# A change to a kernel

A Trainium2 kernel in raw Bass. Each change is traced through the code before it is run; then its result is given, and at the end why.

## The inputs

From the reference program:

~~~python
kernel_name = 'mk_gnn_resnorm_d1_gnn_r64_a16d61'
_drawn_inputs = setup_inputs
def setup_inputs(seed: int=0):
    np.random.seed(seed)
    _w = jnp.asarray
    def _rec_inputs():
        import jax
        import jax.numpy as jnp
        _gk = jax.random.key(seed)
        x = -0.0003713 + 1 * jax.random.normal(jax.random.fold_in(_gk, 1), (50000, 256), jnp.float32)
        _s = jax.random.randint(jax.random.fold_in(_gk, 2), (12500,), 0, 50000, jnp.int32)
        _d = jax.random.randint(jax.random.fold_in(_gk, 3), (12500,), 0, 50000, jnp.int32)
        _loop = jnp.arange(50000, dtype=jnp.int32)
        src = jnp.concatenate([_s, _d, _loop])
        dst = jnp.concatenate([_d, _s, _loop])
        _o = jnp.argsort(dst, stable=True)
        src = src[_o]
        dst = dst[_o]
        return (x, src, dst)
    x, src, dst = _rec_inputs()
    def _L0_gnn_setup():
        import jax, jax.numpy as jnp
        import numpy as np
        N_NODES = 50000
        def _gcn_layer(h_in, W, b, src, dst, norm_edge, n_nodes):
            h = h_in @ W
            msg = h[src] * norm_edge[:, None]
            agg = jax.ops.segment_sum(msg, dst, num_segments=n_nodes)
            return agg + b
        key = jax.random.key(seed)
        ks = jax.random.split(key, 8)
        n, c_in, c_out = (N_NODES, 256, 256)
        hid = 2 * c_out
        E = 12500
        x = jax.random.normal(ks[0], (n, c_in), dtype=jnp.float32)
        edge_index = jax.random.randint(ks[1], (2, E), 0, n, dtype=jnp.int64)
        def glorot(k, fan_in, fan_out):
            s = jnp.sqrt(6.0 / (fan_in + fan_out)).astype(jnp.float32)
            return jax.random.uniform(k, (fan_in, fan_out), jnp.float32, -s, s)
        return {'x': x, 'edge_index': edge_index, 'W1': glorot(ks[2], c_in, hid), 'b1': jnp.zeros((hid,), jnp.float32), 'W2': glorot(ks[3], hid, hid), 'b2': jnp.zeros((hid,), jnp.float32), 'W3': glorot(ks[4], hid, c_out), 'b3': jnp.zeros((c_out,), jnp.float32)}
    _L0_gnn_all = _L0_gnn_setup()
    _L0_gnn_in = {k: v for k, v in _L0_gnn_all.items() if k in ('W1', 'b1', 'W2', 'b2', 'W3', 'b3')}
    del _L0_gnn_all
    return {'x': x, 'src': src, 'dst': dst, 'L0_gnn_W1': _L0_gnn_in['W1'], 'L0_gnn_b1': _L0_gnn_in['b1'], 'L0_gnn_W2': _L0_gnn_in['W2'], 'L0_gnn_b2': _L0_gnn_in['b2'], 'L0_gnn_W3': _L0_gnn_in['W3'], 'L0_gnn_b3': _L0_gnn_in['b3']}
def setup_inputs(seed=0):
    import zlib
    import numpy as np
    out = dict(_drawn_inputs(seed))
    spreads = {'L0_gnn_b1': (0.0, 0.1), 'L0_gnn_b2': (0.0, 0.1), 'L0_gnn_b3': (0.0, 0.1)}
    factors = {}
    for name, (base, spread) in spreads.items():
        noise = np.random.default_rng([zlib.crc32(name.encode()), seed]).standard_normal(out[name].shape)
        drawn = base * np.exp(spread * noise) if base else spread * noise
        out[name] = jnp.asarray(drawn.astype(out[name].dtype))
    for name, factor in factors.items():
        out[name] = (out[name] * factor).astype(out[name].dtype)
    return out
~~~

## The kernel

This version passes the check below. Parts that the changes do not touch are left out, as marked.

~~~python
from contextlib import ExitStack
import concourse.bass as bass
from concourse import mybir
ALU = mybir.AluOpType
ACT = mybir.ActivationFunctionType
AX = mybir.AxisListType
F32 = mybir.dt.float32
F32R = mybir.dt.float32r
BF16 = mybir.dt.bfloat16
I32 = mybir.dt.int32
P = 128
TS = 4
BLK = 250
WIN = 2 * BLK
SLOTS = 128
ROUNDS = 14
RELBIT = 16
CHUNK = 125
EPS = 1e-5
FAR = 1000000.0
def gnn_kernel(nc, x, src, dst, W1, b1, W2, b2, W3, b3, out):
    N, C = x.shape
    E = src.shape[0]
    H = W1.shape[1]
    NS = -(-N // (TS * P))
    NT = NS * TS
    NP = NT * P
    NB = E // BLK
    NCH = E // CHUNK
    KC, KH = C // P, H // P
    TAIL = N - (NS - 1) * TS * P
    TF, TR = TAIL // P, TAIL % P
    assert E % BLK == 0 and E % CHUNK == 0 and N < 1 << RELBIT and NS <= P
    assert TR % 16 == 0 and TR and H == 512 and C == 256
    def dram(name, shape, dt=F32):
        return nc.dram_tensor(name, shape, dt, kind="Internal").ap()
    h1_table = dram("h1_table", (NP, H))
    z_table = dram("z_table", (NP, C))
    dinv_table = dram("dinv_table", (NP, 1))
    weight_table = dram("weight_table", (NP, 1))
    count_table = dram("count_table", (NP, 1))
    sum_table = dram("sum_table", (NP, H))
    sum_half = sum_table.rearrange("n (a c) -> (n a) c", a=H // C)[0:NP, :]
    top = ExitStack()
    def sb(ctx, name, shape, dt=F32):
        return ctx.enter_context(nc.sbuf_tensor(name, shape, dt))
    def ps(ctx, name, shape, dt=F32):
        return ctx.enter_context(nc.psum_tensor(name, shape, dt))
    def sem(name):
        return top.enter_context(nc.semaphore(name))
    with top:
# ... lines 52 to 57 left out
        ident = sb(top, "ident", [P, P])
        iota_free = sb(top, "iota_free", [P, P])
        iota_part = sb(top, "iota_part", [P, 1])
# ... lines 61 to 66 left out
        general_flag = sb(top, "general_flag", [P, 1], I32)
        own_factor = sb(top, "own_factor", [P, 1])
        eps_col = sb(top, "eps_col", [P, 1])
        def make_slots():
            with ExitStack() as ctx:
# ... lines 72 to 117 left out
                def _(sp):
                    with nc.allow_non_contiguous_dma(reason="the first edge of each block"):
                        sp.dma_start(first_i[:], dst.rearrange("(o b k) -> o b k", o=1, k=BLK)[:, :, 0]).then_inc(first_loaded, 16)
                    sp.dma_start(stage1[:], W1.rearrange("(k p) n -> p k n", p=P)).then_inc(weights_loaded, 16)
                    sp.dma_start(stage[:], W2.rearrange("(k p) n -> p k n", p=P)).then_inc(weights_loaded, 16)
                    sp.dma_start(stage3[:], W3.rearrange("(k p) n -> p k n", p=P)).then_inc(weights_loaded, 16)
                    sp.dma_start(b3_all[:], b3.rearrange("(o n) -> o n", o=1).to_broadcast([P, C])).then_inc(weights_loaded, 16)
                    sp.wait_ge(zeros_ready, 1)
                    for row in (0, 32):
                        for n, b in enumerate((b1, b2)):
                            sp.dma_start(bias_f[row:row + 1, n, :], b.rearrange("(o n) -> o n", o=1)).then_inc(bias_loaded, 16)
                @block.gpsimd
                def _(pool):
                    pool.iota(node0[:], [[P, TS]], base=0, channel_multiplier=TS * P, allow_small_or_imprecise_dtypes=True)
                    pool.iota(iota_free[:], [[1, P]], base=0, channel_multiplier=0, allow_small_or_imprecise_dtypes=True)
                    pool.iota(iota_part[:], [[0, 1]], base=0, channel_multiplier=1, allow_small_or_imprecise_dtypes=True)
                    pool.iota(node_id[:], [[P, NT]], base=0, channel_multiplier=1,
                              allow_small_or_imprecise_dtypes=True).then_inc(iotas_ready, 1)
                    pool.memset(win_dst_i[:], 0)
                    pool.memset(win_src_i[:], 0).then_inc(iotas_ready, 1)
                    pool.wait_ge(iotas_ready, 2)
                    pool.wait_ge(blocks_ready, 1)
                    for edges, window, done in ((dst, win_dst_i, dst_windows), (src, win_src_i, src_windows)):
                        blocks = edges.rearrange("(b k) -> b k", k=BLK)
                        for g in range(TS):
                            for h in range(2):
                                pool.indirect_dma_start(
                                    window[0:NS, g, h * BLK:(h + 1) * BLK], None, blocks,
                                    bass.IndirectOffsetOnAxis(ap=block_i[0:NS, h, g:g + 1], axis=0),
                                    bounds_check=NB - 1, oob_is_err=False).then_inc(done, 16)
                @block.scalar
                def _(act):
                    act.wait_ge(weights_loaded, 64)
                    act.activation(w1[0][:], stage1[:], ACT.Copy)
                    act.activation(w2[0][:], stage[:], ACT.Copy)
                    act.activation(w3[0][:], stage3[:], ACT.Copy).then_inc(halves_ready, 1)
                    act.wait_ge(bias_loaded, 64)
                    act.activation(bias12[:], bias_f[:], ACT.Copy).then_inc(halves_ready, 1)
                    act.wait_ge(zeros_ready, 3)
                    act.activation(ones_rows[:], rows_f[:], ACT.Copy)
                @block.tensor
                def _(pe):
                    pe.wait_ge(first_ready, 1)
                    pe.matmul(ps_first[:], ones_f[0:1, :], first_f[:], start=True, stop=True).then_inc(first_spread, 1)
                    pe.wait_ge(stats_ready, 1)
                    pe.matmul(ps_stats[:], ones_f[:], stats[:], start=True, stop=True).then_inc(stats_summed, 1)
                    pe.wait_ge(keys_ready, 1)
                    for g in range(TS):
                        last = pe.transpose(ps_keys[:, g, :], slot_key[0:NS, g, :], ident[0:NS, 0:NS])
                    last.then_inc(keys_turned, 1)
                @block.vector
                def _(dve):
                    count = [0]
                    def link(ins):
                        count[0] += 1
                        ins.then_inc(prep_chain, 1)
                        dve.wait_ge(prep_chain, count[0])
                    dve.memset(bias_f[:], 0.0).then_inc(zeros_ready, 1)
                    dve.memset(eps_col[:], EPS)
# ... lines 177 to 252 left out
        def make_degrees():
            with ExitStack() as ctx:
# ... lines 255 to 272 left out
                def _(sp):
                    sp.wait_ge(counted_zeroed, 1)
                    general = sp.value_load(general_flag[0:1, 0:1], min_val=0, max_val=1)
                    with sp.If(general == 1):
                        sp.dma_start(counted[0:NS], count_table.rearrange("(s g p) o -> s g (p o)", g=TS, p=P)).then_inc(general_loaded, 16)
                        sp.wait_ge(general_loaded, 16)
                    sp.sem_inc(counts_present, 1)
                    sp.wait_ge(dinv_copied, 2)
                    for k, table in enumerate((dinv_table, weight_table)):
                        sp.dma_start(table.rearrange("(s g p) o -> s g (p o)", g=TS, p=P), turned[0:NS, k]).then_inc(tables_stored, 16)
                    sp.wait_ge(tables_stored, 32)
                @block.vector
                def _(dve):
                    count = [0]
                    def link(ins):
                        count[0] += 1
                        ins.then_inc(degree_chain, 1)
                        dve.wait_ge(degree_chain, count[0])
                    dve.memset(counted[:], 0.0).then_inc(counted_zeroed, 1)
                    dve.memset(ones_b[:], 1.0).then_inc(ones_b_ready, 1)
                    link(dve.tensor_scalar(own_factor[:], fast[:, 0:1], 1.0, None, ALU.add))
                    def hot(sup, q):
                        dve.tensor_tensor(
                            one_hot[:, q], iota_free[:].rearrange("p (o n) -> p o n", o=1).to_broadcast([P, TS, P]),
                            slot_rel[:, bass.ts(sup, TS)].rearrange("p (g o) -> p g o", o=1).to_broadcast([P, TS, P]),
                            ALU.is_equal).then_inc(hot_ready, 1)
                    hot(0, 0)
                    hot(1, 1)
                    with dve.Fori(1, NS // 2) as i:
                        for q in range(2):
                            dve.wait_ge(tiles_counted, 2 * i + q - 1)
                            hot(2 * i + q, q)
                    dve.wait_ge(tiles_counted, NS)
                    link(dve.tensor_scalar(degree[:], ps_count[:], fast[:, 0:1], own_factor[:], ALU.mult, ALU.add))
                    dve.wait_ge(general_turned, 1)
                    link(dve.scalar_tensor_tensor(degree[:].rearrange("p (s g) -> p g s", g=TS), ps_general[:, :, 0:NS], fast[:, 1:2],
                                                  degree[:].rearrange("p (s g) -> p g s", g=TS), ALU.mult, ALU.add))
                    dve.sem_inc(degree_ready, 1)
                    dve.wait_ge(root_ready, 1)
                    link(dve.reciprocal(dinv[:], root[:]))
                    link(dve.tensor_scalar(self23[:], dinv[:], own_factor[:], None, ALU.mult))
                    link(dve.tensor_tensor(self1[:], self23[:], dinv[:], ALU.mult))
                    link(dve.tensor_scalar(weight[:], dinv[:], fast[:, 0:1], fast[:, 1:2], ALU.mult, ALU.add))
                    dve.sem_inc(dinv_ready, 1)
                    dve.wait_ge(dinv_turned, 1)
                    dve.tensor_copy(turned[0:NS, 0], ps_dinv[0:NS]).then_inc(dinv_copied, 1)
                    dve.tensor_copy(turned[0:NS, 1], ps_weight[0:NS]).then_inc(dinv_copied, 1)
                @block.scalar
                def _(act):
                    act.wait_ge(degree_ready, 1)
                    act.activation(root[:], degree[:], ACT.Sqrt).then_inc(root_ready, 1)
                @block.tensor
                def _(pe):
                    pe.wait_ge(ones_b_ready, 1)
                    with pe.Fori(0, NS // 2) as i:
                        for q in range(2):
                            pe.wait_ge(hot_ready, 2 * i + q + 1)
                            for g in range(TS):
                                last = pe.matmul(ps_count[:, bass.ds(2 * TS * i + TS * q + g, 1)], one_hot[:, q, g, :], ones_b[:],
                                                 start=True, stop=True)
                            last.then_inc(tiles_counted, 1)
                    pe.wait_ge(counts_present, 1)
                    for g in range(TS):
                        last = pe.transpose(ps_general[:, g, 0:NS], counted[0:NS, g, :], ident[0:NS, 0:NS])
                    last.then_inc(general_turned, 1)
                    pe.wait_ge(dinv_ready, 1)
                    for g in range(TS):
                        pe.transpose(ps_dinv[0:NS, g, :], dinv[:].rearrange("p (s g) -> p g s", g=TS)[:, g, :], ident[:])
                        last = pe.transpose(ps_weight[0:NS, g, :], weight[:].rearrange("p (s g) -> p g s", g=TS)[:, g, :], ident[:])
                    last.then_inc(dinv_turned, 1)
        def loops(body):
            supers = body // TS
            def exists(i, k):
                return not isinstance(i, int) or 0 <= body * i + k < NT
            def follows(i, k, n):
                return not isinstance(i, int) or body * i + k >= n
            def tile_loop(engine, step, ahead=0, behind=0):
                plain, end = 2 if behind else 1, (NT - ahead) // body
                for k in range(-ahead, 0):
                    step(0, k)
                for m in range(plain * body):
                    step(m // body, m % body)
                with engine.Fori(plain, end) as i:
                    for k in range(body):
                        step(i, k)
                for m in range(end * body, NT + behind):
                    step(end, m - end * body)
            def super_loop(engine, step, plain=1):
                end = (NS - 1) // supers
                for n in range(plain * supers):
                    step(n // supers, n % supers)
                with engine.Fori(plain, end) as i:
                    for j in range(supers):
                        step(i, j)
                for n in range(end * supers, NS):
                    step(end, n - end * supers)
            return exists, follows, tile_loop, super_loop
        def super_rows(table, s):
            return table[bass.ds(s * TS * P, TS * P), :].rearrange("(j p) c -> p j c", p=P)
        LAST = (NS - 1) * TS * P
        def load_tail(sp, buffer, table, loaded, tail_loaded):
            sp.dma_start(buffer[0:TR, TF, :], table[LAST + TF * P:N, :]).then_inc(tail_loaded, 16)
            sp.wait_ge(tail_loaded, 16)
            sp.dma_start(buffer[:, 0:TF, :], table[LAST:LAST + TF * P, :].rearrange("(j p) c -> p j c", p=P)).then_inc(loaded, 16)
        def layer1():
            body, RS = 16, 16 // TS
            exists, follows, tile_loop, super_loop = loops(body)
            with ExitStack() as ctx:
                x_in = sb(ctx, "x_in", [P, RS, TS, C])
                slot_rows = sb(ctx, "slot_rows", [P, RS, TS, C])
                slot_weight = sb(ctx, "slot_weight", [P, RS, TS])
                index = sb(ctx, "index", [P, RS, TS], I32)
                pick = sb(ctx, "pick", [P, 4, P])
                scaled = sb(ctx, "scaled", [P, 2, C])
                mixed = sb(ctx, "mixed", [P, 2, C])
                turned_hi = sb(ctx, "turned_hi", [P, 2, KC, P], F32R)
                turned_lo = sb(ctx, "turned_lo", [P, 2, KC, P], F32R)
                dinv_super = sb(ctx, "dinv_super", [P, RS, TS])
                h1_out = sb(ctx, "h1_out", [P, RS, TS, H])
                ps_sum = ps(ctx, "ps_sum", [P, 2, 512])
                ps_turn = ps(ctx, "ps_turn", [P, 2, 512])
                ps_h = ps(ctx, "ps_h", [P, 2, H])
                x_loaded = [sem(f"x_loaded_{j}") for j in range(RS)]
                x_tail_loaded = sem("x_tail_loaded")
                rows_gathered = [sem(f"rows_gathered_{k}") for k in range(body)]
                h1_stored = [sem(f"h1_stored_{j}") for j in range(RS)]
                buffer_free = sem("buffer_free")
                index_ready, buffers_zeroed, pick_ready = sem("index_ready"), sem("buffers_zeroed"), sem("pick_ready")
                sum_ready, scaled_ready, mixed_ready = sem("sum_ready"), sem("scaled_ready"), sem("mixed_ready")
                turn_ready, hi_ready, lo_ready = sem("turn_ready"), sem("hi_ready"), sem("lo_ready")
                product_ready, h1_ready = sem("product_ready"), sem("h1_ready")
                dinv_super_ready = sem("dinv_super_ready")
                block = ctx.enter_context(nc.Block())
                @block.sync
                def _(sp):
                    def step(i, j):
                        if follows(i, j * TS, body):
                            sp.wait_ge(mixed_ready, body * i + TS * (j - RS + 1))
                        if isinstance(i, int) and RS * i + j == NS - 1:
                            load_tail(sp, x_in[:, j % RS], x, x_loaded[j % RS], x_tail_loaded)
                        else:
                            sp.dma_start(x_in[:, j % RS], super_rows(x, RS * i + j)).then_inc(x_loaded[j % RS], 16)
                        if follows(i, j * TS, 2 * TS):
                            store(i, j - 2)
                    def store(i, j):
                        sp.wait_ge(h1_ready, body * i + TS * (j + 1))
                        sp.dma_start(super_rows(h1_table, RS * i + j), h1_out[:, j % RS]).then_inc(h1_stored[j % RS], 16)
                    super_loop(sp, step)
                    store(0, NS - 2)
                    store(0, NS - 1)
                    for j in range(RS):
                        sp.wait_ge(h1_stored[j], 16 * ((NS - 1 - j) // RS + 1))
                @block.gpsimd
                def _(pool):
                    general = pool.value_load(general_flag[0:1, 0:1], min_val=0, max_val=1)
                    bounds = {rows: pool.to_reg(rows - 1) for rows in (N, NP)}
                    pool.memset(slot_weight[:], 0.0)
                    pool.memset(slot_rows[:], 0.0).then_inc(buffers_zeroed, 1)
                    pool.wait_ge(buffers_zeroed, 1)
                    def gather_super(i, j, table, rows):
                        pool.wait_ge(index_ready, RS * i + j + 1)
                        for g in range(TS):
                            k = TS * j + g
                            if follows(i, k, body):
                                pool.wait_ge(sum_ready, body * i + k - body + 1)
                            pool.sem_inc(buffer_free, 1)
                            for buffer, source, n in ((slot_rows[:, j % RS, g, :], table, rows), (slot_weight[:, j % RS, g:g + 1], weight_table, NP)):
                                pool.indirect_dma_start(buffer, None, source, bass.IndirectOffsetOnAxis(ap=index[:, j % RS, g:g + 1], axis=0),
                                                        bounds_check=bounds[n], oob_is_err=False).then_inc(rows_gathered[k % body], 16)
                    def step(i, j):
                        if follows(i, j * TS, body):
                            pool.wait_ge(sum_ready, body * i + TS * (j - RS + 1))
                        pool.tensor_copy(index[:, j % RS], slot_src[:, bass.ds(body * i + TS * j, TS)]).then_inc(index_ready, 1)
                        with pool.If(general == 1):
                            gather_super(i, j, sum_half, NP)
                        with pool.Else():
                            gather_super(i, j, x, N)
                    super_loop(pool, step)
                @block.vector
                def _(dve):
                    def make_pick(i, k):
                        if not exists(i, k):
                            return
                        q, g = k // TS % RS, k % TS
                        dve.wait_ge(rows_gathered[k % body], 32 * (i + k // body + 1))
                        if follows(i, k, 4):
                            dve.wait_ge(sum_ready, body * i + k - 3)
                        dve.tensor_scalar(pick[:, k % 4], iota_free[:], slot_rel[:, bass.ds(body * i + k, 1)], slot_weight[:, q, g:g + 1],
                                          ALU.is_equal, ALU.mult).then_inc(pick_ready, 1)
                    def add_own(i, k):
                        if not exists(i, k):
                            return
                        q, g = k // TS % RS, k % TS
                        if g == 0:
                            dve.wait_ge(x_loaded[q], 16 * (i + k // body + 1))
                        dve.wait_ge(scaled_ready, body * i + k + 1)
                        if follows(i, k, 2):
                            dve.wait_ge(turn_ready, body * i + k - 1)
                        dve.scalar_tensor_tensor(mixed[:, k % 2], x_in[:, q, g], self1[:, bass.ds(body * i + k, 1)], scaled[:, k % 2],
                                                 ALU.mult, ALU.add).then_inc(mixed_ready, 1)
                    def low_half(i, k):
                        if not exists(i, k):
                            return
                        dve.wait_ge(hi_ready, body * i + k + 1)
                        dve.tensor_tensor(turned_lo[:, k % 2].rearrange("p k n -> p (k n)"), ps_turn[:, k % 2, 0:C],
                                          turned_hi[:, k % 2].rearrange("p k n -> p (k n)").bitcast(F32), ALU.subtract).then_inc(lo_ready, 1)
                    def step(i, k):
                        make_pick(i, k + 3)
                        add_own(i, k + 2)
                        low_half(i, k + 1)
                    tile_loop(dve, step, ahead=3)
                @block.scalar
                def _(act):
                    def scale_sum(i, k):
                        if not exists(i, k):
                            return
                        q, g = k // TS % RS, k % TS
                        if g == 0:
                            act.activation(dinv_super[:, q], dinv[:, bass.ds(body * i + k, TS)], ACT.Copy).then_inc(dinv_super_ready, 1)
                            act.wait_ge(dinv_super_ready, RS * i + k // TS + 1)
                        act.wait_ge(sum_ready, body * i + k + 1)
                        if follows(i, k, 2):
                            act.wait_ge(mixed_ready, body * i + k - 1)
                        act.activation(scaled[:, k % 2], ps_sum[:, k % 2, 0:C], ACT.Copy,
                                       scale=dinv_super[:, q, g:g + 1]).then_inc(scaled_ready, 1)
                    def high_half(i, k):
                        if not exists(i, k):
                            return
                        act.wait_ge(turn_ready, body * i + k + 1)
                        if follows(i, k, 2):
                            act.wait_ge(product_ready, body * i + k - 1)
                        act.activation(turned_hi[:, k % 2].rearrange("p k n -> p (k n)"), ps_turn[:, k % 2, 0:C], ACT.Copy).then_inc(hi_ready, 1)
                    def rectify(i, k):
                        if not exists(i, k):
                            return
                        q, g = k // TS % RS, k % TS
                        act.wait_ge(product_ready, body * i + k + 1)
                        if g == 0 and follows(i, k, body):
                            act.wait_ge(h1_stored[q], 16 * (i + k // body))
                        act.activation(h1_out[:, q, g], ps_h[:, k % 2], ACT.Relu, scale=dinv_super[:, q, g:g + 1]).then_inc(h1_ready, 1)
                    def step(i, k):
                        scale_sum(i, k + 2)
                        high_half(i, k + 1)
                        rectify(i, k)
                    tile_loop(act, step, ahead=2)
                @block.tensor
                def _(pe):
                    def sum_slots(i, k):
                        if not exists(i, k):
                            return
                        pe.wait_ge(pick_ready, body * i + k + 1)
                        if follows(i, k, 2):
                            pe.wait_ge(scaled_ready, body * i + k - 1)
                        pe.matmul(ps_sum[:, k % 2, 0:C], pick[:, k % 4], slot_rows[:, k // TS % RS, k % TS], start=True, stop=True).then_inc(sum_ready, 1)
                    def turn(i, k):
                        if not exists(i, k):
                            return
                        pe.wait_ge(mixed_ready, body * i + k + 1)
                        if follows(i, k, 2):
                            pe.wait_ge(lo_ready, body * i + k - 1)
                        for c in range(KC):
                            last = pe.transpose(ps_turn[:, k % 2, c * P:(c + 1) * P], mixed[:, k % 2, c * P:(c + 1) * P], ident[:])
                        last.then_inc(turn_ready, 1)
                    def product(i, k):
                        if not exists(i, k):
                            return
                        if follows(i, k, 2):
                            pe.wait_ge(h1_ready, body * i + k - 1)
                        pe.matmul(ps_h[:, k % 2], ones_rows[:, 0:P], bias12[:, 0, :], start=True, stop=False)
                        pe.wait_ge(lo_ready, body * i + k + 1)
                        for c in range(KC):
                            pe.matmul(ps_h[:, k % 2], turned_hi[:, k % 2, c], w1[0][:, c], start=False, stop=False)
                            pe.matmul(ps_h[:, k % 2], turned_hi[:, k % 2, c], w1[1][:, c], start=False, stop=False)
                            last = pe.matmul(ps_h[:, k % 2], turned_lo[:, k % 2, c], w1[0][:, c], start=False, stop=(c == KC - 1))
                        last.then_inc(product_ready, 1)
                    def step(i, k):
                        sum_slots(i, k + 2)
                        turn(i, k + 1)
                        product(i, k)
                    tile_loop(pe, step, ahead=2)
        def layer2():
            body, RS = 8, 8 // TS
            exists, follows, tile_loop, super_loop = loops(body)
            with ExitStack() as ctx:
# ... lines 557 to 587 left out
                def _(sp):
                    def step(i, j):
                        if follows(i, j * TS, body):
                            sp.wait_ge(mixed_ready, body * i + TS * (j - RS + 1))
                        sp.dma_start(h_in[:, j % RS], super_rows(h1_table, RS * i + j)).then_inc(h_loaded[j % RS], 16)
                        if follows(i, j * TS, 3 * TS):
                            store(i, j - 3)
                    def store(i, j):
                        sp.wait_ge(z_ready, body * i + TS * (j + 1))
                        sp.dma_start(super_rows(z_table, RS * i + j), z_out[:, j % RS]).then_inc(z_stored[j % RS], 16)
                    super_loop(sp, step, plain=2)
                    for s in range(NS - 3, NS):
                        store(0, s)
                    for j in range(RS):
                        sp.wait_ge(z_stored[j], 16 * ((NS - 1 - j) // RS + 1))
                @block.gpsimd
                def _(pool):
                    general = pool.value_load(general_flag[0:1, 0:1], min_val=0, max_val=1)
                    bounds = {rows: pool.to_reg(rows - 1) for rows in (N, NP)}
                    pool.memset(slot_rows[:], 0.0).then_inc(buffers_zeroed, 1)
                    pool.wait_ge(buffers_zeroed, 1)
                    def gather_super(i, j, table, rows):
                        pool.wait_ge(index_ready, RS * i + j + 1)
                        pool.sem_inc(buffer_free, 1)
                        for g in range(TS):
                            pool.indirect_dma_start(slot_rows[:, j % RS, g, :], None, table, bass.IndirectOffsetOnAxis(ap=index[:, j % RS, g:g + 1], axis=0),
                                                    bounds_check=bounds[rows], oob_is_err=False).then_inc(rows_gathered[j % RS], 16)
                    def step(i, j):
                        if follows(i, j * TS, body):
                            pool.wait_ge(slots_lo_ready, body * i + TS * (j - RS + 1))
                        pool.tensor_copy(index[:, j % RS], slot_src[:, bass.ds(body * i + TS * j, TS)]).then_inc(index_ready, 1)
                        with pool.If(general == 1):
                            gather_super(i, j, sum_table, NP)
                        with pool.Else():
                            gather_super(i, j, h1_table, N)
                    super_loop(pool, step)
# ... lines 624 to 681 left out
                def _(act):
                    def slots_high(i, k):
                        if not exists(i, k):
                            return
                        q, g = k // TS % 2, k % TS
                        if g == 0:
                            act.wait_ge(rows_gathered[q], TS * 16 * (i + k // body + 1))
                        if follows(i, k, 2):
                            act.wait_ge(sum_ready, body * i + k - 1)
                        act.activation(slots_hi[:, k % 2], slot_rows[:, q, g], ACT.Copy).then_inc(slots_hi_ready, 1)
                    def scale_sum(i, k):
                        if not exists(i, k):
                            return
                        q, g = k // TS % 2, k % TS
                        if g == 0:
                            act.activation(dinv_super[:, q], dinv[:, bass.ds(body * i + k, TS)], ACT.Copy).then_inc(dinv_super_ready, 1)
                            act.wait_ge(dinv_super_ready, 2 * i + k // TS + 1)
                        act.wait_ge(sum_ready, body * i + k + 1)
                        if follows(i, k, 2):
                            act.wait_ge(mixed_ready, body * i + k - 1)
                        act.activation(scaled[:, k % 2], ps_sum[:, k % 2], ACT.Copy,
                                       scale=dinv_super[:, q, g:g + 1]).then_inc(scaled_ready, 1)
                    def high_half(i, k):
                        if not exists(i, k):
                            return
                        q, g = k // TS % 2, k % TS
                        act.wait_ge(turn_ready, body * i + k + 1)
                        if g == 0 and follows(i, k, 2 * TS):
                            act.wait_ge(product_ready, body * i + k - TS)
                        act.activation(turned_hi[:, q, :, bass.ts(g, P)], ps_turn[:, k % 2].rearrange("p (k n) -> p k n", n=P),
                                       ACT.Copy).then_inc(hi_ready, 1)
                    def hidden_high(i, k):
                        if not exists(i, k):
                            return
                        q, f = k // TS % 2, k % TS
                        act.wait_ge(product_ready, body * i + k + 1)
                        if f == 0 and follows(i, k, 2 * TS):
                            act.wait_ge(z_product_ready, body * i + k - TS)
                        act.activation(hidden_hi[:, q, f], ps_h[:, k % 2], ACT.Relu).then_inc(hidden_hi_ready, 1)
                    def step(i, k):
                        slots_high(i, k + 3)
                        scale_sum(i, k + 2)
                        high_half(i, k + 1)
                        hidden_high(i, k - TS)
                    tile_loop(act, step, ahead=3, behind=TS)
                @block.tensor
                def _(pe):
                    def sum_slots(i, k):
# ... lines 730 to 735 left out
                        pe.matmul(ps_sum[:, k % 2], pick[:, k % 2], slots_hi[:, k % 2], start=True, stop=False)
                        pe.matmul(ps_sum[:, k % 2], pick[:, k % 2], slots_lo[:, k % 2], start=False, stop=True).then_inc(sum_ready, 1)
                    def turn(i, k):
                        if not exists(i, k):
                            return
# ... lines 741 to 774 left out
                    def step(i, k):
                        sum_slots(i, k + 2)
                        turn(i, k + 1)
                        product(i, k - TS)
                        product3(i, k - 2 * TS)
                    tile_loop(pe, step, ahead=2, behind=2 * TS)
        def layer3():
            body, RS = 16, 16 // TS
            exists, follows, tile_loop, super_loop = loops(body)
            with ExitStack() as ctx:
# ... lines 785 to 816 left out
                def _(sp):
                    def step(i, j):
                        if follows(i, j * TS, body):
                            sp.wait_ge(y_ready, body * i + TS * (j - RS + 1))
                        sp.dma_start(z_in[:, j % RS], super_rows(z_table, RS * i + j)).then_inc(z_loaded[j % RS], 16)
                        if isinstance(i, int) and RS * i + j == NS - 1:
                            load_tail(sp, x_in[:, j % RS], x, x_loaded[j % RS], x_tail_loaded)
                        else:
                            sp.dma_start(x_in[:, j % RS], super_rows(x, RS * i + j)).then_inc(x_loaded[j % RS], 16)
                        if follows(i, j * TS, body):
                            store(i, j - RS)
                    def store(i, j):
                        sp.wait_ge(out_ready, body * i + TS * (j + 1))
                        sp.dma_start(super_rows(out, RS * i + j), rows_out[:, j % RS]).then_inc(out_stored[j % RS], 16)
                    super_loop(sp, step)
                    for s in range(NS - RS, NS - 1):
                        store(0, s)
                    sp.wait_ge(out_ready, NT)
                    r = (NS - 1) % RS
                    sp.dma_start(out[LAST:LAST + TF * P, :].rearrange("(j p) c -> p j c", p=P), rows_out[:, r, 0:TF, :]).then_inc(out_stored[r], 16)
                    sp.dma_start(out[LAST + TF * P:N, :], rows_out[0:TR, r, TF, :]).then_inc(tail_stored, 16)
                    for j in range(RS):
                        sp.wait_ge(out_stored[j], 16 * ((NS - 1 - j) // RS + 1))
                    sp.wait_ge(tail_stored, 16)
                @block.gpsimd
                def _(pool):
                    general = pool.value_load(general_flag[0:1, 0:1], min_val=0, max_val=1)
                    bounds = {rows: pool.to_reg(rows - 1) for rows in (N, NP)}
                    pool.memset(slot_rows[:], 0.0).then_inc(buffers_zeroed, 1)
                    pool.wait_ge(buffers_zeroed, 1)
                    def gather_super(i, j, table, rows):
                        pool.wait_ge(index_ready, RS * i + j + 1)
                        for g in range(TS):
                            k = TS * j + g
                            if follows(i, k, body):
                                pool.wait_ge(sum_ready, body * i + k - body + 1)
                            pool.sem_inc(buffer_free, 1)
                            pool.indirect_dma_start(slot_rows[:, j % RS, g, :], None, table, bass.IndirectOffsetOnAxis(ap=index[:, j % RS, g:g + 1], axis=0),
                                                    bounds_check=bounds[rows], oob_is_err=False).then_inc(rows_gathered[k % body], 16)
                    def step(i, j):
                        if follows(i, j * TS, body):
                            pool.wait_ge(sum_ready, body * i + TS * (j - RS + 1))
                        pool.tensor_copy(index[:, j % RS], slot_src[:, bass.ds(body * i + TS * j, TS)]).then_inc(index_ready, 1)
                        with pool.If(general == 1):
                            gather_super(i, j, sum_half, NP)
                        with pool.Else():
                            gather_super(i, j, z_table, N)
                    super_loop(pool, step)
                @block.tensor
                def _(pe):
                    def step(i, k):
                        q, g = k // TS % RS, k % TS
                        if g == 0:
                            pe.wait_ge(z_loaded[q], 16 * (i + k // body + 1))
                        if follows(i, k, 4):
                            pe.wait_ge(layer_ready, body * i + k - 3)
                        pe.matmul(ps_sum[:, k % 4, 0:C], own[:], z_in[:, q, g], start=True, stop=False)
                        pe.wait_ge(rows_gathered[k % body], 16 * (i + k // body + 1))
                        pe.wait_ge(pick_ready, body * i + k + 1)
                        pe.matmul(ps_sum[:, k % 4, 0:C], pick[:, k % 4], slot_rows[:, q, g], start=False, stop=True).then_inc(sum_ready, 1)
                    pe.wait_ge(own_ready, 1)
                    tile_loop(pe, step)
                @block.vector
                def _(dve):
                    def make_pick(i, k):
                        if not exists(i, k):
                            return
                        if follows(i, k, 4):
                            dve.wait_ge(sum_ready, body * i + k - 3)
                        dve.tensor_scalar(pick[:, k % 4], iota_free[:], slot_rel[:, bass.ds(body * i + k, 1)], None,
                                          ALU.is_equal).then_inc(pick_ready, 1)
                    def add_bias(i, k):
                        if not exists(i, k):
# ... lines 890 to 893 left out
                        dve.scalar_tensor_tensor(layer[:, k % 2], ps_sum[:, k % 4, 0:C], dinv[:, bass.ds(body * i + k, 1)], b3_all[:],
                                                 ALU.mult, ALU.add).then_inc(layer_ready, 1)
                    def add_residual(i, k):
                        if not exists(i, k):
# ... lines 898 to 903 left out
                        dve.wait_ge(layer_ready, body * i + k + 1)
                        dve.scalar_tensor_tensor(y[:, q, g], layer[:, k % 2], 0.0, x_in[:, q, g], ALU.max, ALU.add).then_inc(y_ready, 1)
                    def statistics(i, k):
                        if not exists(i, k):
                            return
                        dve.wait_ge(y_ready, body * i + k + 1)
                        dve.bn_stats(halves[:, k // TS % RS, k % TS], y[:, k // TS % RS, k % TS]).then_inc(halves_ready, 1)
                    def join_parts(i, k):
# ... lines 912 to 916 left out
                        dve.tensor_tensor(twice_mean[:, q], halves[:, q, :, 1], halves[:, q, :, 4], ALU.add)
                        dve.tensor_tensor(spread[:, q], halves[:, q, :, 2], halves[:, q, :, 5], ALU.add).then_inc(parts_ready, 1)
                    def join_variance(i, k):
                        if not exists(i, k) or k % TS != TS - 1:
                            return
                        q, s = k // TS % RS, RS * i + k // TS
                        dve.wait_ge(parts_ready, 2 * s + 1)
                        dve.scalar_tensor_tensor(gap_square[:, q], gap[:, q], C / 4.0, gap[:, q], ALU.mult, ALU.mult).then_inc(parts_ready, 1)
                        dve.wait_ge(parts_ready, 2 * s + 2)
                        dve.tensor_tensor(variance[:, q], gap_square[:, q], spread[:, q], ALU.add).then_inc(variance_ready, 1)
                    def reciprocal_std(i, k):
                        if not exists(i, k) or k % TS != TS - 1:
                            return
                        q = k // TS % RS
                        dve.wait_ge(std_ready, RS * i + k // TS + 1)
                        dve.reciprocal(rstd[:, q], std[:, q]).then_inc(rstd_ready, 1)
                    def shift_of(i, k):
                        if not exists(i, k) or k % TS != TS - 1:
                            return
                        q = k // TS % RS
                        dve.wait_ge(rstd_ready, RS * i + k // TS + 1)
                        dve.scalar_tensor_tensor(shift[:, q], twice_mean[:, q], -0.5, rstd[:, q], ALU.mult, ALU.mult).then_inc(shift_ready, 1)
                    def step(i, k):
                        make_pick(i, k + 3)
                        add_bias(i, k)
                        add_residual(i, k - 1)
                        statistics(i, k - 2)
                        join_parts(i, k - 3)
                        join_variance(i, k - 3)
                        reciprocal_std(i, k - 4)
                        shift_of(i, k - 4)
                    dve.tensor_scalar(own[:], ident[:], own_factor[:], None, ALU.mult).then_inc(own_ready, 1)
                    tile_loop(dve, step, ahead=3, behind=4)
                @block.scalar
                def _(act):
                    def step(i, k):
                        if not exists(i, k) or k % TS != TS - 1:
                            return
                        q = k // TS % RS
                        act.wait_ge(variance_ready, RS * i + k // TS + 1)
                        if follows(i, k, body):
                            act.wait_ge(rstd_ready, RS * i + k // TS - RS + 1)
                        act.activation(std[:, q], variance[:, q], ACT.Sqrt, bias=eps_col[:], scale=1.0 / C).then_inc(std_ready, 1)
                        act.wait_ge(shift_ready, RS * i + k // TS + 1)
                        if follows(i, k, body):
                            act.wait_ge(out_stored[q], 16 * (i + k // body))
                        for g in range(TS):
                            act.activation(rows_out[:, q, g], y[:, q, g], ACT.Identity, bias=shift[:, q, g:g + 1],
                                           scale=rstd[:, q, g:g + 1]).then_inc(out_ready, 1)
                    tile_loop(act, step)
        make_slots()
        make_degrees()
        layer1()
        layer2()
        layer3()
_INS = ["x", "src", "dst", "L0_gnn_W1", "L0_gnn_b1", "L0_gnn_W2", "L0_gnn_b2", "L0_gnn_W3", "L0_gnn_b3"]
def kernel(**inputs):
    import numpy as np
    import concourse.bacc as bacc
    from concourse.bass_utils import run_bass_kernel_spmd
    nc = bacc.Bacc("TRN2", target_bir_lowering=False, num_devices=1)
    arrays, args = {}, []
    for name in _INS:
        a = np.ascontiguousarray(inputs[name])
        arrays[f"in_{name}"] = a
        args.append(nc.dram_tensor(f"in_{name}", a.shape, mybir.dt.from_np(a.dtype), kind="ExternalInput").ap())
    args.append(nc.dram_tensor("out_rows", inputs["x"].shape, F32, kind="ExternalOutput").ap())
    gnn_kernel(nc, *args)
    r = run_bass_kernel_spmd(nc, [arrays], core_ids=[0])
    return r.results[0]["out_rows"]
~~~

## The check

Each version is built for the chip and then run in the instruction-level simulator with its race detector on. The run must end, and the outputs must be finite and agree with the reference within bounds. A version can fail by a data race, a semaphore race, a deadlock, NaN or inf, wrong values, a read of memory that it has not written, or a refusal by the build. The simulator fills memory that was never written with NaN and refuses most reads of bytes that still belong to an earlier tile. The race detector takes semaphore waits and drains, with what follows from them, as order. Queue order serves between TensorE's matmuls and transposes, except in the row-tile case below; on another engine it does not order a compute instruction's write after an earlier compute instruction's read, whatever the distance. It also counts as data races, when nothing orders them, two engines on one PSUM bank and 32-partition quadrant, reads included; two matmuls from different row tiles of one tiling mode into one bank and quadrant; and two Pool instructions in which different Q7 cores both read or both write the same 16 partitions, the cores being counted from each operand's start partition. A wait on an engine's compute instruction covers its earlier compute instructions. Most reads of SBUF or PSUM bytes last written under another tensor's name are refused, padding included.

## Change 1, to the kernel above

~~~diff
--- before.py
+++ after.py
@@ -374,6 +374,113 @@
             sp.dma_start(buffer[0:TR, TF, :], table[LAST + TF * P:N, :]).then_inc(tail_loaded, 16)
             sp.wait_ge(tail_loaded, 16)
             sp.dma_start(buffer[:, 0:TF, :], table[LAST:LAST + TF * P, :].rearrange("(j p) c -> p j c", p=P)).then_inc(loaded, 16)
+        edges_loaded, sums_cleared, constants_ready = sem("edges_loaded"), sem("sums_cleared"), sem("constants_ready")
+        wide_ready, wide_turned, equal_ready = sem("wide_ready"), sem("wide_turned"), sem("equal_ready")
+        repeats_ready, count_ready, write_ready = sem("repeats_ready"), sem("count_ready"), sem("write_ready")
+        chunk_gathered, rows_scaled, new_ready = sem("chunk_gathered"), sem("rows_scaled"), sem("new_ready")
+        total_ready, chunk_scattered, pool_step = sem("total_ready"), sem("chunk_scattered"), sem("pool_step")
+        def general_sums(tag, turn, width, table, weighted, sums, gathers_before):
+            with ExitStack() as ctx:
+                src_all = sb(ctx, f"src_all_{tag}", [CHUNK, NCH], I32)
+                dst_all = sb(ctx, f"dst_all_{tag}", [CHUNK, NCH], I32)
+                dst_f = sb(ctx, f"dst_f_{tag}", [CHUNK, NCH])
+                zeros = sb(ctx, f"zeros_{tag}", [P, TS, width])
+                before = sb(ctx, f"before_{tag}", [CHUNK, CHUNK])
+                dst_wide = sb(ctx, f"dst_wide_{tag}", [CHUNK, CHUNK])
+                equal = sb(ctx, f"equal_{tag}", [CHUNK, CHUNK])
+                repeats = sb(ctx, f"repeats_{tag}", [CHUNK, CHUNK])
+                n_before = sb(ctx, f"n_before_{tag}", [CHUNK, 1])
+                src_col = sb(ctx, f"src_col_{tag}", [CHUNK, 1], I32)
+                dst_col = sb(ctx, f"dst_col_{tag}", [CHUNK, 1], I32)
+                write_col = sb(ctx, f"write_col_{tag}", [CHUNK, 2], I32)
+                rows = sb(ctx, f"rows_{tag}", [CHUNK, width])
+                row_weight = sb(ctx, f"row_weight_{tag}", [CHUNK, 1])
+                old = sb(ctx, f"old_{tag}", [CHUNK, width])
+                total = sb(ctx, f"total_{tag}", [CHUNK, width])
+                ps_dst = ps(ctx, f"ps_dst_{tag}", [CHUNK, CHUNK])
+                ps_new = ps(ctx, f"ps_new_{tag}", [CHUNK, width])
+                n_gathers = 1 + (table is not None) + weighted
+                chunk0 = turn * NCH
+                block = ctx.enter_context(nc.Block())
+                @block.sync
+                def _(sp):
+                    general = sp.value_load(general_flag[0:1, 0:1], min_val=0, max_val=1)
+                    with sp.If(general == 1):
+                        sp.dma_start(src_all[:], src.rearrange("(p c) -> p c", p=CHUNK)).then_inc(edges_loaded, 16)
+                        sp.dma_start(dst_all[:], dst.rearrange("(p c) -> p c", p=CHUNK)).then_inc(edges_loaded, 16)
+                        sp.wait_ge(constants_ready, 2 * turn + 1)
+                        with sp.Fori(0, NS) as s:
+                            sp.dma_start(sums[bass.ds(s * TS * P, TS * P), :].rearrange("(p j) c -> p j c", p=P), zeros[:]).then_inc(sums_cleared, 16)
+                        sp.wait_ge(sums_cleared, 16 * NS * (turn + 1))
+                @block.gpsimd
+                def _(pool):
+                    general = pool.value_load(general_flag[0:1, 0:1], min_val=0, max_val=1)
+                    bounds = {n: pool.to_reg(n - 1) for n in (N, NP)}
+                    def gather(buffer, source, n, index):
+                        pool.indirect_dma_start(buffer, None, source, bass.IndirectOffsetOnAxis(ap=index, axis=0),
+                                                bounds_check=bounds[n], oob_is_err=False).then_inc(chunk_gathered, 16)
+                    with pool.If(general == 1):
+                        pool.wait_ge(sums_cleared, 16 * NS * (turn + 1))
+                        with pool.Fori(0, NCH // 2) as i:
+                            for k in range(2):
+                                pool.wait_ge(write_ready, chunk0 + 2 * i + k + 1)
+                                pool.sem_inc(pool_step, 1)
+                                if table is not None:
+                                    gather(rows[:], table, N, src_col[:])
+                                if weighted:
+                                    gather(row_weight[:], dinv_table, NP, src_col[:])
+                                gather(old[:], sums, NP, dst_col[:])
+                                pool.wait_ge(total_ready, chunk0 + 2 * i + k + 1)
+                                pool.sem_inc(pool_step, 1)
+                                pool.indirect_dma_start(sums, bass.IndirectOffsetOnAxis(ap=write_col[:, k:k + 1], axis=0), total[:], None,
+                                                        bounds_check=bounds[NP], oob_is_err=False).then_inc(chunk_scattered, 16)
+                                pool.wait_ge(chunk_scattered, 16 * (chunk0 + 2 * i + k + 1))
+                                pool.sem_inc(pool_step, 1)
+                @block.vector
+                def _(dve):
+                    general = dve.value_load(general_flag[0:1, 0:1], min_val=0, max_val=1)
+                    with dve.If(general == 1):
+                        dve.memset(rows[:], 1.0)
+                        dve.tensor_scalar(before[:], iota_free[0:CHUNK, 0:CHUNK], iota_part[0:CHUNK, :], None, ALU.is_lt)
+                        dve.memset(zeros[:], 0.0).then_inc(constants_ready, 1)
+                        dve.wait_ge(edges_loaded, 32 * (turn + 1))
+                        dve.tensor_copy(dst_f[:], dst_all[:]).then_inc(constants_ready, 1)
+                        dve.wait_ge(constants_ready, 2 * turn + 2)
+                        with dve.Fori(0, NCH // 2) as i:
+                            for k in range(2):
+                                c = 2 * i + k
+                                this_dst = dst_f[:, bass.ds(c, 1)]
+                                dve.tensor_copy(dst_wide[:], this_dst.to_broadcast([CHUNK, CHUNK])).then_inc(wide_ready, 1)
+                                dve.tensor_copy(src_col[:], src_all[:, bass.ds(c, 1)])
+                                dve.tensor_copy(dst_col[:], dst_all[:, bass.ds(c, 1)])
+                                dve.wait_ge(wide_turned, chunk0 + c + 1)
+                                dve.tensor_scalar(equal[:], ps_dst[:], this_dst, None, ALU.is_equal).then_inc(equal_ready, 1)
+                                dve.wait_ge(equal_ready, chunk0 + c + 1)
+                                dve.tensor_tensor(repeats[:], equal[:], before[:], ALU.mult).then_inc(repeats_ready, 1)
+                                dve.wait_ge(repeats_ready, chunk0 + c + 1)
+                                dve.tensor_reduce(n_before[:], repeats[:], AX.X, ALU.add).then_inc(count_ready, 1)
+                                dve.wait_ge(count_ready, chunk0 + c + 1)
+                                dve.scalar_tensor_tensor(write_col[:, k:k + 1], n_before[:], FAR, this_dst, ALU.mult, ALU.add).then_inc(write_ready, 1)
+                                dve.wait_ge(chunk_gathered, 16 * (gathers_before + n_gathers * (c + 1)))
+                                if weighted:
+                                    dve.tensor_scalar(rows[:], rows[:], row_weight[:], None, ALU.mult).then_inc(rows_scaled, 1)
+                                dve.wait_ge(new_ready, chunk0 + c + 1)
+                                dve.tensor_tensor(total[:], ps_new[:], old[:], ALU.add).then_inc(total_ready, 1)
+                @block.tensor
+                def _(pe):
+                    general = pe.value_load(general_flag[0:1, 0:1], min_val=0, max_val=1)
+                    with pe.If(general == 1):
+                        with pe.Fori(0, NCH // 2) as i:
+                            for k in range(2):
+                                c = 2 * i + k
+                                pe.wait_ge(wide_ready, chunk0 + c + 1)
+                                pe.transpose(ps_dst[:], dst_wide[:], ident[0:CHUNK, 0:CHUNK]).then_inc(wide_turned, 1)
+                                pe.wait_ge(equal_ready, chunk0 + c + 1)
+                                if weighted:
+                                    pe.wait_ge(rows_scaled, c + 1)
+                                else:
+                                    pe.wait_ge(chunk_gathered, 16 * (gathers_before + n_gathers * (c + 1)))
+                                pe.matmul(ps_new[:], equal[:], rows[:], start=True, stop=True).then_inc(new_ready, 1)
         def layer1():
             body, RS = 16, 16 // TS
             exists, follows, tile_loop, super_loop = loops(body)
@@ -965,9 +1072,13 @@
                                            scale=rstd[:, q, g:g + 1]).then_inc(out_ready, 1)
                     tile_loop(act, step)
         make_slots()
+        general_sums("count", 0, 1, None, False, count_table, 0)
         make_degrees()
+        general_sums("one", 1, C, x, True, sum_half, NCH)
         layer1()
+        general_sums("two", 2, H, h1_table, False, sum_table, 4 * NCH)
         layer2()
+        general_sums("three", 3, C, z_table, False, sum_half, 6 * NCH)
         layer3()
 _INS = ["x", "src", "dst", "L0_gnn_W1", "L0_gnn_b1", "L0_gnn_W2", "L0_gnn_b2", "L0_gnn_W3", "L0_gnn_b3"]
 def kernel(**inputs):
~~~

### Trace

1. Hunks in order.
- Hunk 1a adds fifteen semaphores under `top`: `edges_loaded`, `sums_cleared`, `constants_ready`, `wide_ready`, `wide_turned`, `equal_ready`, `repeats_ready`, `count_ready`, `write_ready`, `chunk_gathered`, `rows_scaled`, `new_ready`, `total_ready`, `chunk_scattered`, `pool_step`.
- Hunk 1b adds `general_sums` with 17 SBUF tensors, two PSUM tensors (`ps_dst`, `ps_new`), and one Block whose SP, Pool, DVE and PE bodies sit under `If(general == 1)`.
- Hunk 2 calls it four times: "count" before `make_degrees`, "one" before `layer1`, "two" before `layer2`, "three" before `layer3`.

2. Constants. E = 12500 + 12500 + 50000 = 75000, N = 50000, NS = ceil(50000/512) = 98, NT = 392, NP = 50176, NCH = 75000/125 = 600. `NCH // 2` = 300 trips of two chunks covers all 600.

3. Which side does `general_flag` select? The drawn edges give 25000/392, about 64 non-loop edges per 128-node tile, against 8 * ROUNDS = 112 slots filled, with a spread near 8. The flag's computation is in omitted lines. The old program gives independent evidence: under flag 1, `make_degrees` loads `count_table`, and layer 1 gathers from `sum_half`. No printed line of the old program writes either table, and both are Internal DRAM. That version passes, so the flag is almost surely 0 for this input. The new If bodies are then built but not executed.

4. What does execute with flag 0? Four times, `value_load(general_flag[0:1, 0:1])` runs on SP, Pool, DVE and PE, along with two `pool.to_reg` calls. Who writes the flag first? It is allocated under `top`, and in the old code SP reads it at the start of `make_degrees` with no semaphore from `make_slots` except `counted_zeroed`, an increment of the new block. The Block boundary orders the flag's write before the read, and the first new Block stands behind that same boundary. No printed later block writes the flag, so reads by four engines do not conflict.

5. Could skipped branches leave an unskipped waiter? Waits on the new semaphores are all inside the Ifs: SP on `constants_ready` and `sums_cleared`, Pool on `sums_cleared`, `write_ready`, `total_ready` and `chunk_scattered`, DVE on `edges_loaded` and others, PE on `wide_ready`, `equal_ready`, `rows_scaled` or `chunk_gathered`. All four engines read the same flag and skip together. No layer waits on any of the fifteen. ScalarE has no body and owes nothing.

6. Do the new allocations disturb later tensors? `general_sums` closes its ExitStack before the next stage opens, so bytes are reused. With flag 0 nothing is written under the new names, and later stages write their buffers as before. Top tensors such as `ident`, `dinv` and `slot_src` stay allocated and are not in the released range.

7. Space for width 512: three [125,600] tensors take 7200 bytes per partition, `zeros` takes 4*512*4 = 8192, four 125-column tensors take 2000, `rows`, `old` and `total` take 6144, and the columns a few dozen. That is about 24 KiB. Layer 1 alone holds `x_in` 16 KiB, `slot_rows` 16 KiB and `h1_out` 32 KiB over the same top tensors, so this stage is smaller than one already fitting. PSUM: `ps_new` is 512 fp32 = 2 KiB, one bank, and `ps_dst` is 500 bytes. Two banks fit in eight.

8. Are operands legal at build?
- `pe.transpose(ps_dst[:], dst_wide[:], ident[0:CHUNK, 0:CHUNK])` is fp32 [125,125], into PSUM.
- `pe.matmul(ps_new[:], equal[:], rows[:])` has K = 125, M = 125, N = 1, 256 or 512, within one bank, with both operands plain fp32 in SBUF.
- DVE `tensor_scalar(equal[:], ps_dst[:], this_dst, ...)` takes one PSUM tensor and an fp32 pointer scalar. `tensor_tensor(total[:], ps_new[:], old[:])` has one PSUM input and one SBUF input.
- `scalar_tensor_tensor` writes int32 `write_col`, in SBUF. The largest value, 124*1e6 + 50000, fits in int32.
- All operands start at partition 0. Pool touches only SBUF and DRAM.

9. Are the DRAM views legal? `sums[bass.ds(s*TS*P, TS*P), :].rearrange("(p j) c -> p j c", p=P)` is [128,4,width], matching `zeros`. With width 1 the last dimension has step 1. The last trip, s = 97, covers rows 49664 to 50175, inside NP. `sum_half` is a view of NP rows of 256 columns. `src.rearrange("(p c) -> p c", p=CHUNK)` is [125,600] with contiguous rows.

10. Are the counts consistent, should the branch run? Gathers: "count" has 1 per chunk, 600. "one" has 3, 1800, so 2400 = 4*NCH before "two". "two" has 2, 1200, so 3600 = 6*NCH before "three". "one" begins after 600 = NCH. All match the call arguments. `constants_ready` gains 2 per turn. SP waits 2*turn+1, which comes with `memset(zeros)`, and DVE waits 2*turn+2. `sums_cleared` gains 98*16 per turn, matching `16 * NS * (turn + 1)`. `rows_scaled` is incremented only in "one", so `c + 1` is right without `chunk0`.

11. Chunk trips, c = 0, 301, 599, in "one". DVE writes `src_col` and `dst_col`, then `write_col`, with `write_ready` at 600+c+1. Pool gathers behind it, DVE waits for all three gathers, scales `rows`, and PE multiplies. DVE adds `old` into `total` and Pool scatters behind `total_ready`, then waits for `chunk_scattered`. The next chunk's gathers follow that wait, so the read-add-write through `sums` is ordered. Repeated destinations receive an index beyond NP-1 and are dropped, leaving unique targets.

12. The largest wait value is 16*(3600+2*600) = 76800 on `chunk_gathered`. Could that be refused? It is formed from the loop register and is not reached with flag 0. With flag 0 it remains a build uncertainty only.

13. Semaphore number: the Trainium skill's page on the architecture gives 256 per core. Layer 1 declares 38: 4+1+16+4 in the lists and the tail, and 13 single ones. Layer 3 is of similar size, and layer 2, slots and degrees are partly hidden but show smaller sets. A total around 150 to 190, plus 15, stays below the 256 on the core, of which some are reserved, though it cannot be formed exactly.

14. Python scope: the new names bind in `gnn_kernel` before the calls. `layer1` assigns its own locals, and the tags make tensor names distinct. `iota_part` and `iota_free` are top tensors written in `make_slots`.

15. Weighing: no certain fault appears. The riskiest new executed access is `value_load` of `general_flag` on DVE and PE, closed by the Block boundary after `make_slots`. The remaining doubt lies in build limits: semaphore total, registers, and the 76800 wait. The fast path should compute exactly as before, and the forecast is a pass.

Verdict before the run: it passes the check (chance of passing: 91 in 100).

### Result

The version passed the check.

## Why change 1 passed

A near version was refused by the build:

~~~text
ValueError: Your last dimension for count_table ap.ap=[[1, 128], [128, 4]] isn't contiguous! This results in O(n) DMAs for 1 element each. Fix or silence with `dma_start(..., allow_slow_non_contiguous=True)` or `with nc.allow_non_contiguous_dma(reason=...)`, which add [1, 1] padding
  line 1094, in kernel: gnn_kernel(nc, *args)
  line 1074, in gnn_kernel: general_sums("count", 1, None, False, count_table)
  line 404, in general_sums: @block.sync
  line 412, in _: sp.dma_start(super_rows(sums, s), zeros[:]).then_inc(sums_cleared, 16)
~~~

From that version to this one (the hunks that bear on the fault; 8 others are left out):

~~~diff
--- before.py
+++ after.py
@@ -408,8 +409,8 @@
                         sp.dma_start(src_all[:], src.rearrange("(p c) -> p c", p=CHUNK)).then_inc(edges_loaded, 16)
                         sp.dma_start(dst_all[:], dst.rearrange("(p c) -> p c", p=CHUNK)).then_inc(edges_loaded, 16)
-                        sp.wait_ge(constants_ready, 1)
+                        sp.wait_ge(constants_ready, 2 * turn + 1)
                         with sp.Fori(0, NS) as s:
-                            sp.dma_start(super_rows(sums, s), zeros[:]).then_inc(sums_cleared, 16)
-                        sp.wait_ge(sums_cleared, 16 * NS)
+                            sp.dma_start(sums[bass.ds(s * TS * P, TS * P), :].rearrange("(p j) c -> p j c", p=P), zeros[:]).then_inc(sums_cleared, 16)
+                        sp.wait_ge(sums_cleared, 16 * NS * (turn + 1))
                 @block.gpsimd
                 def _(pool):
~~~

The narrow call is the easiest place to break: `general_sums("count", 0, 1, None, False, count_table, 0)` clears a table one fp32 wide. The builder wants the last dimension of a DMA pattern contiguous. That rule comes from the message.

The near version stored `zeros[:]` through `super_rows(sums, s)`, whose `"(j p) c -> p j c"` puts row 128*j + p in slot [p, j]. At width 1 this leaves `[[1, 128], [128, 4]]`: four single elements 128 apart per partition. The message names that pattern for `count_table` and that store.

The passing version uses `.rearrange("(p j) c -> p j c", p=P)`. Row 4*p + j gives step 4 over 128 partitions and step 1 over 4 elements, so each partition has one run of 16 bytes. Both views cover the same 512 rows, and every source value is zero, so the changed row assignment does not change the result. The If body is built whatever the flag's value, so the builder meets the store even if the run skips it.

The near version's printed waits, `sp.wait_ge(constants_ready, 1)` and `sp.wait_ge(sums_cleared, 16 * NS)`, carry no `turn`, which suggests that each call made its own semaphores. The hunks that would show this are left out, and the message stops in the first call and shows nothing about their number.

Execution of the general bodies is likely not exercised here: the former program passed without printed writers for `count_table` or `sum_half`.

On a chip. No chip run of this version is shown, and a pass in the simulator leaves that open.

The trace in hindsight. The decisive check is in step 9: "With width 1 the last dimension has step 1", with rows 49664 to 50175 on the last trip. It closed the point that the near version failed on, though step 15 ranked `value_load` as the riskiest access instead.

Step 1 is false in "17 SBUF tensors": the function allocates 16.

Step 3 infers the flag from behaviour because its computation is left out. Steps 4 and 5 build on it. Step 13's total of 150 to 190 is an estimate over hidden declarations.

The pass settles the build doubts of steps 12, 13 and 15: the 76800 wait, the registers and the semaphore total. The gather counts 600, 2400 and 3600 recount correctly, but the general path itself is likely not run.

To carry over. When a helper that clears or copies tables by a rearranged view is called with width 1, write out the pattern after the unit dimension drops and check that its last step is 1. Do this also for code under a runtime branch that the test input skips, since the builder still checks it.
